# Two-pass normalised-adjacency kernel: buffer-free semaphores given a starting credit, waits renumbered, and the output store's completion awaited on the issuing engine

A Trainium2 kernel in raw Bass, reviewed for correctness before it was run.

## The reference

~~~python
import numpy as np
import jax
import jax.numpy as jnp
def _softmax(x, axis=-1):
    return jax.nn.softmax(x, axis=axis)
def _gelu(x):
    return jax.nn.gelu(x, approximate=True)
def _silu(x):
    return jax.nn.silu(x)
def _sigmoid(x):
    return jax.nn.sigmoid(x)
def _layernorm(x, axis=-1, eps=1e-05):
    m = jnp.mean(x, axis=axis, keepdims=True)
    v = jnp.var(x, axis=axis, keepdims=True)
    return (x - m) / jnp.sqrt(v + eps)
def _scatter_add(tgt, idx, src, axis=0):
    return tgt.at[idx].add(src)
def _segment_sum(src, seg, n):
    return jax.ops.segment_sum(src, seg, n)
kernel_name = 'mk_adj_preln_d1_adj_r2_415518'
def setup_inputs(seed: int=0):
    np.random.seed(seed)
    _w = jnp.asarray
    def _rec_inputs():
        import jax
        import jax.numpy as jnp
        _gk = jax.random.key(seed)
        x = -0.0005207 + 1.001 * jax.random.normal(jax.random.fold_in(_gk, 1), (8192, 256), jnp.float32)
        _a = jax.random.bernoulli(jax.random.fold_in(_gk, 2), 0.000976562, (8192, 8192))
        _a = jnp.logical_or(_a, jnp.eye(8192, dtype=bool))
        _af = _a.astype(jnp.float32)
        _af = _af * jax.random.uniform(jax.random.fold_in(_gk, 3), (8192, 8192), jnp.float32, 0.05, 1)
        adj = _af
        return (x, adj)
    x, adj = _rec_inputs()
    def _L0_gnn_setup():
        import jax, jax.numpy as jnp
        import numpy as np
        N = 2048
        IN_F = 256
        OUT_F = 256
        key = jax.random.key(seed)
        k1, k2, k3, k4 = jax.random.split(key, 4)
        x = jax.random.normal(k1, (N, IN_F), dtype=jnp.float32)
        adj = jax.random.uniform(k2, (N, N), dtype=jnp.float32)
        bound = 1.0 / np.sqrt(IN_F)
        W = jax.random.uniform(k3, (OUT_F, IN_F), minval=-bound, maxval=bound, dtype=jnp.float32)
        b = jax.random.uniform(k4, (OUT_F,), minval=-bound, maxval=bound, dtype=jnp.float32)
        return {'x': x, 'adj': adj, 'W': W, 'b': b}
    _L0_gnn_all = _L0_gnn_setup()
    _L0_gnn_in = {k: v for k, v in _L0_gnn_all.items() if k in ('W', 'b')}
    del _L0_gnn_all
    return {'x': x, 'adj': adj, 'L0_gnn_W': _L0_gnn_in['W'], 'L0_gnn_b': _L0_gnn_in['b']}
def reference(x, adj, L0_gnn_W, L0_gnn_b):
    import jax
    import jax.numpy as jnp
    def _L0_gnn_ref(x, adj, W, b):
        import jax, jax.numpy as jnp
        import numpy as np
        N = 2048
        IN_F = 256
        OUT_F = 256
        adj_hat = adj + jnp.eye(adj.shape[0], dtype=adj.dtype)
        d = 1.0 / jnp.sqrt(adj_hat.sum(axis=1))
        norm_adj = d[:, None] * adj_hat * d[None, :]
        h = norm_adj @ x
        return h @ W.T + b
    h = jnp.maximum(_layernorm(x, axis=-1), 0.0)
    x = x + _L0_gnn_ref(h, adj, L0_gnn_W, L0_gnn_b)
    return x
_drawn_inputs = setup_inputs
def setup_inputs(seed=0):
    import zlib
    import numpy as np
    out = dict(_drawn_inputs(seed))
    spreads = {}
    factors = {}
    for name, (base, spread) in spreads.items():
        noise = np.random.default_rng([zlib.crc32(name.encode()), seed]).standard_normal(out[name].shape)
        drawn = base * np.exp(spread * noise) if base else spread * noise
        out[name] = jnp.asarray(drawn.astype(out[name].dtype))
    for name, factor in factors.items():
        out[name] = (out[name] * factor).astype(out[name].dtype)
    return out
~~~

## The kernel before

This version passed the check below.

~~~python
from contextlib import ExitStack
import concourse.bass as bass
from concourse import mybir
P = 128
N = 8192
F = 256
R = 512
C = R // P
BLOCKS = N // R
GROUP = 4
GROUPS = BLOCKS // GROUP
BODY = 4
AHEAD = C * BODY
ROW_BODIES = BLOCKS // BODY
LN_EPS = 1e-5
GW = 2 * F + 2
SUMMED = F + 2
SUM4, MIX4, MUL4 = "NNNN", "TNTN", "TTTT"
PASS1_LOOPS = [[(SUM4, 2), (SUM4, 2)], [(MIX4, 2), (SUM4, 2)], [(MIX4, 2), (MIX4, 2)], [(MIX4, 2), (MUL4, 2)]]
class Phase:
    def __init__(self, second, group, loops, bodies_before, t_before, rows_before, acc_before):
        self.second, self.group, self.loops = second, group, loops
        self.row0 = GROUP * group
        self.bodies = sum(n for _, n in loops)
        self.t_units = sum(kind.count("T") * n for kind, n in loops)
        self.n_units = sum(kind.count("N") * n for kind, n in loops)
        self.t_first = GROUP * group if second else 0
        self.n_first = GROUP * group
        self.bodies_before, self.t_before = bodies_before, t_before
        self.rows_before, self.acc_before = rows_before, acc_before
    def parts(self):
        body = t = n = 0
        for kind, count in self.loops:
            yield kind, count, body, t, n
            body += count
            t += count * kind.count("T")
            n += count * kind.count("N")
def phases():
    found, bodies, t, rows, acc = [], 0, 0, 0, 0
    plans = [(False, g, PASS1_LOOPS[g]) for g in range(GROUPS)]
    plans += [(True, g, [(MUL4, GROUPS - g)]) for g in range(GROUPS)]
    for second, g, loops in plans:
        ph = Phase(second, g, loops, bodies, t, rows, acc)
        found.append(ph)
        bodies += GROUP * ph.bodies
        t += GROUP * ph.t_units
        rows += GROUP
        acc += GROUP if ph.t_units else 0
    return found
def gnn_kernel(nc, x_rows, adj_t, adj_n, w_t, bias, out_rows):
    f32, f32r = mybir.dt.float32, mybir.dt.float32r
    ALU, ACT, AX = mybir.AluOpType, mybir.ActivationFunctionType, mybir.AxisListType.X
    PHASES = phases()
    FIRST, SECOND = PHASES[:GROUPS], PHASES[GROUPS:]
    base_dram = nc.dram_tensor("base_dram", (BLOCKS, P, C, F), f32)
    ctx = ExitStack()
    with ctx:
        def sb(name, shape, dt=f32):
            return ctx.enter_context(nc.sbuf_tensor(name, shape, dt))
        def pb(name, shape):
            return ctx.enter_context(nc.psum_tensor(name, shape, f32))
        def sem(name):
            return ctx.enter_context(nc.semaphore(name))
        G = sb("G", [P, N // P, GW], f32r)
        raw = [sb(f"raw{s}", [P, C, R]) for s in range(BODY)]
        a_hi = sb("a_hi", [P, C, R], f32r)
        a_lo = sb("a_lo", [P, C, R], f32r)
        wt = sb("wt", [P, 2, F])
        bias_all = sb("bias_all", [P, F])
        ident = sb("ident", [P, P])
        zeros = sb("zeros", [P, P], f32r)
        minus_half = sb("minus_half", [P, C])
        x_in = sb("x_in", [P, C, F])
        x_bias = sb("x_bias", [P, C, F])
        h = sb("h", [P, C, F])
        h_t = sb("h_t", [P, 2, R])
        stats = sb("stats", [P, C, 6])
        meanvar = sb("meanvar", [P, C, 2])
        var_eps = sb("var_eps", [P, C])
        rstd = sb("rstd", [P, C])
        newton = sb("newton", [P, C])
        sums = sb("sums", [P, C, BLOCKS])
        total = sb("total", [P, C])
        total2 = sb("total2", [P, C])
        d_all = sb("d_all", [P, N // P])
        part = sb("part", [P, C, SUMMED])
        g_all = sb("g_all", [P, C, F])
        base_in = x_in
        scaled = h
        result = g_all
        acc = pb("acc", [P, C, 512])
        tr_ps = pb("tr_ps", [P, 2, 512])
        g_ps = pb("g_ps", [P, 2, 512])
        raw_in = [sem(f"raw_in{s}") for s in range(BODY)]
        act_done = sem("act_done")
        dve_done = sem("dve_done")
        tile_used = sem("tile_used")
        const_in = sem("const_in")
        ident0 = sem("ident0")
        const_ready = sem("const_ready")
        x_here = sem("x_here")
        x_free = sem("x_free")
        stats_ready = sem("stats_ready")
        pool_step = sem("pool_step")
        h_ready = sem("h_ready")
        tr_ready = sem("tr_ready")
        ht_ready = sem("ht_ready")
        g_ready = sem("g_ready")
        g_used = sem("g_used")
        act_sums = sem("act_sums")
        sums_free = sem("sums_free")
        total_ready = sem("total_ready")
        d_ready = sem("d_ready")
        dve_step = sem("dve_step")
        G_ready = sem("G_ready")
        base_ready = sem("base_ready")
        base_stored = sem("base_stored")
        base_here = sem("base_here")
        acc_free = sem("acc_free")
        scaled_ready = sem("scaled_ready")
        out_ready = sem("out_ready")
        out_stored = sem("out_stored")
        pool_gate = sem("pool_gate")
        dve_gate = sem("dve_gate")
        def gate(eng, signal):
            eng.sem_inc(signal, 1)
        block = ctx.enter_context(nc.Block())
        @block.sync
        def _(sp):
            sp.dma_start(wt[:, :, :], w_t).then_inc(const_in, 16)
            sp.dma_start(bias_all[:, :], bias[0:1, :].broadcast_to([P, F])).then_inc(const_in, 16)
            def load(ph, row, kind, body, t0, n0, i):
                t, n = t0 + i * kind.count("T"), n0 + i * kind.count("N")
                for s, what in enumerate(kind):
                    unit = BODY * body + s
                    sp.wait_ge(act_done, C * unit + C)
                    sp.wait_ge(dve_done, C * unit + C)
                    if what == "T":
                        src = adj_t[bass.ds(ph.row0 + row, 1), bass.ds(ph.t_first + t, 1), :, :, :]
                        t = t + 1
                    else:
                        src = adj_n[bass.ds(ph.row0 + row, 1), bass.ds(ph.n_first + n, 1), :, :, :]
                        n = n + 1
                    sp.dma_start(raw[s][:, :, :], src.rearrange("a b p c j -> (a b p) c j")).then_inc(raw_in[s], 16)
            for ph in PHASES:
                with sp.Fori(0, GROUP) as row:
                    if not ph.second:
                        sp.wait_ge(x_free, ph.rows_before + row)
                        sp.dma_start(x_in[:, :, :], x_rows[bass.ds(ph.row0 + row, 1), :, :, :].rearrange(
                            "a p c f -> (a p) c f")).then_inc(x_here, 16)
                    for kind, count, body0, t0, n0 in ph.parts():
                        with sp.Fori(0, count) as i:
                            load(ph, row, kind, ph.bodies_before + ph.bodies * row + body0 + i, t0, n0, i)
        @block.gpsimd
        def _(pool):
            pool.memset(ident[:, :], 0.0).then_inc(ident0, 1)
            pool.memset(minus_half[:, :], -0.5)
            pool.memset(zeros[:, :].bitcast(f32), 0.0)
            pool.memset(G[:, :, F:F + 2].bitcast(f32), 1.0)
            pool.wait_ge(ident0, 1)
            pool.affine_select(out=ident[:, :], in_=ident[:, :], compare_op=ALU.not_equal, fill=1.0, base=0,
                               pattern=[[-1, P]], channel_multiplier=1).then_inc(const_ready, 1)
            pool.wait_ge(const_ready, 1)
            pool.wait_ge(const_in, 32)
            STEPS = 10
            def rsqrt(step, out, v):
                step(pool.tensor_tensor(out, v, minus_half[:, :], ALU.pow))
                step(pool.tensor_tensor(newton[:, :], out, out, ALU.mult))
                step(pool.tensor_tensor(newton[:, :], newton[:, :], v, ALU.mult))
                step(pool.tensor_scalar(newton[:, :], newton[:, :], -0.5, 1.5, ALU.mult, ALU.add))
                return pool.tensor_tensor(out, out, newton[:, :], ALU.mult)
            for ph in FIRST:
                with pool.Fori(0, GROUP) as row:
                    done = [0]
                    at = ph.rows_before + row
                    def step(ins):
                        done[0] += 1
                        ins.then_inc(pool_step, 1)
                        pool.wait_ge(pool_step, at * STEPS + done[0])
                        gate(pool, pool_gate)
                    pool.wait_ge(stats_ready, at + 1)
                    gate(pool, pool_gate)
                    step(pool.tensor_scalar(var_eps[:, :], meanvar[:, :, 1], LN_EPS, None, ALU.add))
                    step(rsqrt(step, rstd[:, :], var_eps[:, :]))
                    for c in range(C):
                        last = pool.tensor_scalar(h[:, c, :], x_in[:, c, :], meanvar[:, c, 0:1], rstd[:, c:c + 1],
                                                  ALU.subtract, ALU.mult)
                    last.then_inc(h_ready, 1)
                    bias_c = bias_all[:, :].rearrange("p (a f) -> p a f", a=1).broadcast_to([P, C, F])
                    pool.tensor_tensor(x_bias[:, :, :], x_in[:, :, :], bias_c, ALU.add).then_inc(x_free, 1)
                    pool.wait_ge(total_ready, at + 1)
                    rsqrt(step, total2[:, :], total[:, :]).then_inc(d_ready, 1)
                    assert done[0] == STEPS
                    pool.wait_ge(base_ready, at + 1)
                    gate(pool, pool_gate)
                    pool.dma_start(base_dram[bass.ds(at, 1), :, :, :].rearrange("a p c f -> (a p) c f"),
                                   x_bias[:, :, :]).then_inc(base_stored, 16)
                    pool.wait_ge(base_stored, 16 * at + 16)
            for ph in SECOND:
                with pool.Fori(0, GROUP) as row:
                    at = ph.row0 + row
                    pool.wait_ge(out_ready, at)
                    gate(pool, pool_gate)
                    pool.dma_start(base_in[:, :, :], base_dram[bass.ds(at, 1), :, :, :].rearrange(
                        "a p c f -> (a p) c f")).then_inc(base_here, 16)
                    pool.wait_ge(out_ready, at + 1)
                    gate(pool, pool_gate)
                    pool.dma_start(out_rows[bass.ds(at, 1), :, :, :].rearrange("a p c f -> (a p) c f"),
                                   result[:, :, :]).then_inc(out_stored, 16)
            pool.wait_ge(out_stored, 16 * BLOCKS)
        @block.scalar
        def _(act):
            act.sem_inc(act_done, AHEAD)
            def units(ph, row, kind, body, t0, n0, i):
                t = ph.t_before + ph.t_units * row + t0 + i * kind.count("T")
                n = n0 + i * kind.count("N")
                for s, what in enumerate(kind):
                    act.wait_ge(raw_in[s], 16 * (body + 1))
                    if what == "T":
                        for b in range(C):
                            act.wait_ge(tile_used, C * t + b + 1)
                            nc.scalar.copy(a_hi[:, b, :], raw[s][:, b, :]).then_inc(act_done, 1)
                        t = t + 1
                    else:
                        for c in range(C // 2):
                            nc.scalar.activation(raw[s][:, c, :], raw[s][:, c, :], ACT.Copy,
                                                 accum_out=sums[:, c, bass.ds(n, 1)]).then_inc(act_done, 2)
                        n = n + 1
            for ph in FIRST:
                with act.Fori(0, GROUP) as row:
                    at = ph.rows_before + row
                    for k, (kind, count, body0, t0, n0) in enumerate(ph.parts()):
                        if n0 == 0 and "N" in kind:
                            act.wait_ge(sums_free, at)
                        with act.Fori(0, count) as i:
                            units(ph, row, kind, ph.bodies_before + ph.bodies * row + body0 + i, t0, n0, i)
                        if k == 0:
                            act.wait_ge(tr_ready, at + 1)
                            nc.scalar.activation(h_t[:, 0, :], tr_ps[:, 0, :], ACT.Relu)
                            nc.scalar.activation(h_t[:, 1, :], tr_ps[:, 1, :], ACT.Relu).then_inc(ht_ready, 1)
            for ph in SECOND:
                with act.Fori(0, GROUP) as row:
                    at = ph.row0 + row
                    for kind, count, body0, t0, n0 in ph.parts():
                        with act.Fori(0, count) as i:
                            units(ph, row, kind, ph.bodies_before + ph.bodies * row + body0 + i, t0, n0, i)
                    act.wait_ge(tile_used, C * (ph.t_before + ph.t_units * (row + 1)) + C)
                    act.wait_ge(out_ready, at)
                    for c in range(C):
                        nc.scalar.activation(scaled[:, c, :], acc[:, c, F:2 * F], ACT.Copy,
                                             scale=d_all[:, bass.ds(C * at + c, 1)]).then_inc(scaled_ready, 1)
        @block.vector
        def _(dve):
            dve.sem_inc(dve_done, AHEAD)
            dve.sem_inc(acc_free, C)
            def steps(ph):
                return 3 if ph.t_units else 2
            def steps_before(ph):
                return GROUP * sum(steps(p) for p in FIRST[:ph.group])
            def units(ph, row, kind, body, t0, n0, i):
                n = n0 + i * kind.count("N")
                for s, what in enumerate(kind):
                    if what == "T":
                        for b in range(C):
                            dve.wait_ge(act_done, AHEAD + C * (BODY * body + s) + b + 1)
                            nc.vector.tensor_tensor(a_lo[:, b, :], raw[s][:, b, :], a_hi[:, b, :].bitcast(f32),
                                                    ALU.subtract).then_inc(dve_done, 1)
                    else:
                        dve.wait_ge(raw_in[s], 16 * (body + 1))
                        nc.vector.tensor_reduce(sums[:, C // 2:C, bass.ds(n, 1)], raw[s][:, C // 2:C, :], AX,
                                                ALU.add).then_inc(dve_done, C)
                        n = n + 1
            for ph in FIRST:
                with dve.Fori(0, GROUP) as row:
                    done = [0]
                    at = ph.rows_before + row
                    def step(ins):
                        done[0] += 1
                        ins.then_inc(dve_step, 1)
                        dve.wait_ge(dve_step, steps_before(ph) + row * steps(ph) + done[0])
                    dve.wait_ge(x_here, 16 * at + 16)
                    for c in range(C):
                        last = nc.vector.bn_stats(stats[:, c, :], x_in[:, c, :])
                    step(last)
                    gate(dve, dve_gate)
                    for c in range(C):
                        last = nc.vector.bn_aggr(meanvar[:, c, :], stats[:, c, :])
                    last.then_inc(stats_ready, 1)
                    for kind, count, body0, t0, n0 in ph.parts():
                        with dve.Fori(0, count) as i:
                            units(ph, row, kind, ph.bodies_before + ph.bodies * row + body0 + i, t0, n0, i)
                    row_done = AHEAD + C * BODY * (ph.bodies_before + ph.bodies * (row + 1))
                    dve.wait_ge(act_done, row_done)
                    dve.wait_ge(dve_done, row_done)
                    nc.vector.tensor_reduce(total[:, :], sums[:, :, 0:ph.n_units], AX, ALU.add).then_inc(sums_free, 1)
                    dve.wait_ge(sums_free, at + 1)
                    if ph.t_units:
                        dve.wait_ge(tile_used, C * (ph.t_before + ph.t_units * (row + 1)) + C)
                        for c in range(C):
                            nc.vector.tensor_copy(part[:, c, :], acc[:, c, 0:SUMMED]).then_inc(acc_free, 1)
                        dve.wait_ge(acc_free, C * (ph.acc_before + row + 2))
                        nc.vector.scalar_tensor_tensor(out=total[:, :], in0=part[:, :, F], scalar=1.0,
                                                       in1=total[:, :], op0=ALU.add, op1=ALU.add).then_inc(total_ready, 1)
                    else:
                        nc.vector.tensor_scalar(total[:, :], total[:, :], 1.0, None, ALU.add).then_inc(total_ready, 1)
                    dve.wait_ge(d_ready, at + 1)
                    step(nc.vector.tensor_copy(d_all[:, bass.ds(C * at, C)], total2[:, :]))
                    dve.wait_ge(g_ready, at + 1)
                    for c in range(C):
                        g_c = g_ps[:, c // 2, F * (c % 2):F * (c % 2) + F]
                        nc.vector.tensor_scalar(g_all[:, c, :], g_c, total2[:, c:c + 1], None, ALU.mult)
                        last = nc.vector.tensor_scalar(G[:, bass.ds(C * at + c, 1), 0:F], g_c, total2[:, c:c + 1], None, ALU.mult)
                    last.then_inc(g_used, 1)
                    dve.wait_ge(g_used, at + 1)
                    nc.vector.tensor_tensor(G[:, bass.ds(C * at, C), F + 2:GW], g_all[:, :, :],
                                            G[:, bass.ds(C * at, C), 0:F].bitcast(f32), ALU.subtract).then_inc(G_ready, 1)
                    if ph.t_units:
                        step(nc.vector.tensor_tensor(g_all[:, :, :], g_all[:, :, :], part[:, :, 0:F], ALU.add))
                    dve.wait_ge(x_free, at + 1)
                    for c in range(C):
                        last = nc.vector.scalar_tensor_tensor(out=x_bias[:, c, :], in0=g_all[:, c, :],
                                                              scalar=total2[:, c:c + 1], in1=x_bias[:, c, :],
                                                              op0=ALU.mult, op1=ALU.add)
                    last.then_inc(base_ready, 1)
                    assert done[0] == steps(ph)
            for ph in SECOND:
                with dve.Fori(0, GROUP) as row:
                    at = ph.row0 + row
                    for kind, count, body0, t0, n0 in ph.parts():
                        with dve.Fori(0, count) as i:
                            units(ph, row, kind, ph.bodies_before + ph.bodies * row + body0 + i, t0, n0, i)
                    dve.wait_ge(base_here, 16 * at + 16)
                    for c in range(C):
                        dve.wait_ge(scaled_ready, C * at + c + 1)
                        nc.vector.scalar_tensor_tensor(out=scaled[:, c, :], in0=acc[:, c, 0:F],
                                                       scalar=d_all[:, bass.ds(C * at + c, 1)], in1=scaled[:, c, :],
                                                       op0=ALU.mult, op1=ALU.add).then_inc(acc_free, 1)
                    dve.wait_ge(acc_free, C * (ph.acc_before + row + 2))
                    dve.wait_ge(out_stored, 16 * at)
                    nc.vector.tensor_tensor(result[:, :, :], scaled[:, :, :], base_in[:, :, :],
                                            ALU.add).then_inc(out_ready, 1)
        @block.tensor
        def _(pe):
            pe.sem_inc(tile_used, C)
            pe.wait_ge(const_ready, 1)
            pe.wait_ge(const_in, 32)
            def products(ph, kind, body, t0, i):
                t = t0 + i * kind.count("T")
                for s in [s for s, what in enumerate(kind) if what == "T"]:
                    for b in range(C):
                        k = C * (ph.t_first + t) + b
                        pe.wait_ge(dve_done, AHEAD + C * (BODY * body + s) + b + 1)
                        for c in range(C):
                            hi = a_hi[:, b, P * c:P * c + P]
                            lo = a_lo[:, b, P * c:P * c + P]
                            if ph.second:
                                Gk = G[:, bass.ds(k, 1), :]
                                pe_mm(acc[:, c, 0:F], hi, Gk[:, :, 0:F])
                                pe_mm(acc[:, c, F:2 * F], hi, Gk[:, :, F + 2:GW])
                                last = pe_mm(acc[:, c, 0:F], lo, Gk[:, :, 0:F])
                            else:
                                Gk = G[:, bass.ds(k, 1), :]
                                pe_mm(acc[:, c, 0:SUMMED], hi, Gk[:, :, 0:SUMMED])
                                pe_mm(acc[:, c, 0:F], hi, Gk[:, :, F + 2:GW])
                                last = pe_mm(acc[:, c, 0:SUMMED], lo, Gk[:, :, 0:SUMMED])
                        last.then_inc(tile_used, 1)
                    t = t + 1
                return last
            def pe_mm(out, stationary, moving, start=False):
                return nc.tensor.matmul(out, stationary, moving, start=start, stop=False, skip_group_check=True)
            def open_banks(count):
                for c in range(C):
                    pe.wait_ge(acc_free, count + c + 1)
                    pe_mm(acc[:, c, 0:2], zeros[:, :], zeros[:, 0:2], start=True)
            for ph in FIRST:
                with pe.Fori(0, GROUP) as row:
                    at = ph.rows_before + row
                    pe.wait_ge(h_ready, at + 1)
                    for k in range(2):
                        for c in range(C):
                            last = nc.tensor.transpose(tr_ps[:, k, P * c:P * c + P], h[:, c, P * k:P * k + P], ident[:, :])
                    last.then_inc(tr_ready, 1)
                    if ph.t_units:
                        open_banks(C * (ph.acc_before + row))
                        if ph.group:
                            pe.wait_ge(G_ready, GROUP * ph.group)
                    parts = list(ph.parts())
                    for j, (kind, count, body0, t0, n0) in enumerate(parts):
                        if "T" in kind:
                            with pe.Fori(0, count) as i:
                                products(ph, kind, ph.bodies_before + ph.bodies * row + body0 + i, t0, i)
                        if j == 0:
                            pe.wait_ge(ht_ready, at + 1)
                            pe.wait_ge(g_used, at)
                            for c in range(C):
                                for k in range(2):
                                    last = nc.tensor.matmul(g_ps[:, c // 2, F * (c % 2):F * (c % 2) + F],
                                                            h_t[:, k, P * c:P * c + P], wt[:, k, :],
                                                            start=(k == 0), stop=(k == 1))
                            last.then_inc(g_ready, 1)
            pe.wait_ge(G_ready, BLOCKS)
            for ph in SECOND:
                with pe.Fori(0, GROUP) as row:
                    open_banks(C * (ph.acc_before + row))
                    for kind, count, body0, t0, n0 in ph.parts():
                        with pe.Fori(0, count) as i:
                            products(ph, kind, ph.bodies_before + ph.bodies * row + body0 + i, t0, i)
def kernel(x, adj, L0_gnn_W, L0_gnn_b):
    import numpy as np
    import concourse.bacc as bacc
    from concourse.bass_utils import run_bass_kernel_spmd
    x, adj = np.asarray(x), np.asarray(adj)
    W, b = np.asarray(L0_gnn_W), np.asarray(L0_gnn_b)
    x_rows = np.ascontiguousarray(x.reshape(BLOCKS, C, P, F).transpose(0, 2, 1, 3))
    adj_t = np.ascontiguousarray(adj.reshape(BLOCKS, R, BLOCKS, C, P).transpose(0, 2, 4, 3, 1))
    adj_n = np.ascontiguousarray(adj.reshape(BLOCKS, C, P, BLOCKS, R).transpose(0, 3, 2, 1, 4))
    w_t = np.ascontiguousarray(W.T.reshape(2, P, F).transpose(1, 0, 2))
    bias = np.ascontiguousarray(b.reshape(1, F))
    given = {"x_rows": x_rows, "adj_t": adj_t, "adj_n": adj_n, "w_t": w_t, "bias": bias}
    nc = bacc.Bacc("TRN2", target_bir_lowering=False, num_devices=1)
    args = [nc.dram_tensor(name, a.shape, mybir.dt.from_np(a.dtype), kind="ExternalInput").ap()
            for name, a in given.items()]
    out = nc.dram_tensor("out_rows", x_rows.shape, mybir.dt.float32, kind="ExternalOutput").ap()
    gnn_kernel(nc, *args, out)
    r = run_bass_kernel_spmd(nc, [given], core_ids=[0])
    got = r.results[0]["out_rows"]
    return np.ascontiguousarray(got.transpose(0, 2, 1, 3).reshape(N, F))
~~~

## The change

The kernel adds a graph layer on a pre-normalised input to the input itself, streaming the adjacency in two passes and keeping the scaled features in SBUF as a high and a low part. This version gives `x_free`, `g_used`, `sums_free` and `out_ready` one credit at the start of the Vector program, as `act_done`, `dve_done`, `tile_used` and `acc_free` already have. Every wait on them rises by one, so no first trip waits for the value zero. The output store is now awaited by GpSimd at the end of each row, and the Vector engine learns that `result` is free through `base_here`.

~~~diff
--- before.py
+++ after.py
@@ -144,9 +144,9 @@
                     sp.dma_start(raw[s][:, :, :], src.rearrange("a b p c j -> (a b p) c j")).then_inc(raw_in[s], 16)
             for ph in PHASES:
                 with sp.Fori(0, GROUP) as row:
                     if not ph.second:
-                        sp.wait_ge(x_free, ph.rows_before + row)
+                        sp.wait_ge(x_free, ph.rows_before + row + 1)
                         sp.dma_start(x_in[:, :, :], x_rows[bass.ds(ph.row0 + row, 1), :, :, :].rearrange(
                             "a p c f -> (a p) c f")).then_inc(x_here, 16)
                     for kind, count, body0, t0, n0 in ph.parts():
                         with sp.Fori(0, count) as i:
@@ -198,17 +198,17 @@
                     pool.wait_ge(base_stored, 16 * at + 16)
             for ph in SECOND:
                 with pool.Fori(0, GROUP) as row:
                     at = ph.row0 + row
-                    pool.wait_ge(out_ready, at)
+                    pool.wait_ge(out_ready, at + 1)
                     gate(pool, pool_gate)
                     pool.dma_start(base_in[:, :, :], base_dram[bass.ds(at, 1), :, :, :].rearrange(
                         "a p c f -> (a p) c f")).then_inc(base_here, 16)
-                    pool.wait_ge(out_ready, at + 1)
+                    pool.wait_ge(out_ready, at + 2)
                     gate(pool, pool_gate)
                     pool.dma_start(out_rows[bass.ds(at, 1), :, :, :].rearrange("a p c f -> (a p) c f"),
                                    result[:, :, :]).then_inc(out_stored, 16)
-            pool.wait_ge(out_stored, 16 * BLOCKS)
+                    pool.wait_ge(out_stored, 16 * at + 16)
         @block.scalar
         def _(act):
             act.sem_inc(act_done, AHEAD)
             def units(ph, row, kind, body, t0, n0, i):
@@ -230,9 +230,9 @@
                 with act.Fori(0, GROUP) as row:
                     at = ph.rows_before + row
                     for k, (kind, count, body0, t0, n0) in enumerate(ph.parts()):
                         if n0 == 0 and "N" in kind:
-                            act.wait_ge(sums_free, at)
+                            act.wait_ge(sums_free, at + 1)
                         with act.Fori(0, count) as i:
                             units(ph, row, kind, ph.bodies_before + ph.bodies * row + body0 + i, t0, n0, i)
                         if k == 0:
                             act.wait_ge(tr_ready, at + 1)
@@ -244,16 +244,18 @@
                     for kind, count, body0, t0, n0 in ph.parts():
                         with act.Fori(0, count) as i:
                             units(ph, row, kind, ph.bodies_before + ph.bodies * row + body0 + i, t0, n0, i)
                     act.wait_ge(tile_used, C * (ph.t_before + ph.t_units * (row + 1)) + C)
-                    act.wait_ge(out_ready, at)
+                    act.wait_ge(out_ready, at + 1)
                     for c in range(C):
                         nc.scalar.activation(scaled[:, c, :], acc[:, c, F:2 * F], ACT.Copy,
                                              scale=d_all[:, bass.ds(C * at + c, 1)]).then_inc(scaled_ready, 1)
         @block.vector
         def _(dve):
             dve.sem_inc(dve_done, AHEAD)
             dve.sem_inc(acc_free, C)
+            for buffer_free in (x_free, g_used, sums_free, out_ready):
+                dve.sem_inc(buffer_free, 1)
             def steps(ph):
                 return 3 if ph.t_units else 2
             def steps_before(ph):
                 return GROUP * sum(steps(p) for p in FIRST[:ph.group])
@@ -292,9 +294,9 @@
                     row_done = AHEAD + C * BODY * (ph.bodies_before + ph.bodies * (row + 1))
                     dve.wait_ge(act_done, row_done)
                     dve.wait_ge(dve_done, row_done)
                     nc.vector.tensor_reduce(total[:, :], sums[:, :, 0:ph.n_units], AX, ALU.add).then_inc(sums_free, 1)
-                    dve.wait_ge(sums_free, at + 1)
+                    dve.wait_ge(sums_free, at + 2)
                     if ph.t_units:
                         dve.wait_ge(tile_used, C * (ph.t_before + ph.t_units * (row + 1)) + C)
                         for c in range(C):
                             nc.vector.tensor_copy(part[:, c, :], acc[:, c, 0:SUMMED]).then_inc(acc_free, 1)
@@ -310,14 +312,14 @@
                         g_c = g_ps[:, c // 2, F * (c % 2):F * (c % 2) + F]
                         nc.vector.tensor_scalar(g_all[:, c, :], g_c, total2[:, c:c + 1], None, ALU.mult)
                         last = nc.vector.tensor_scalar(G[:, bass.ds(C * at + c, 1), 0:F], g_c, total2[:, c:c + 1], None, ALU.mult)
                     last.then_inc(g_used, 1)
-                    dve.wait_ge(g_used, at + 1)
+                    dve.wait_ge(g_used, at + 2)
                     nc.vector.tensor_tensor(G[:, bass.ds(C * at, C), F + 2:GW], g_all[:, :, :],
                                             G[:, bass.ds(C * at, C), 0:F].bitcast(f32), ALU.subtract).then_inc(G_ready, 1)
                     if ph.t_units:
                         step(nc.vector.tensor_tensor(g_all[:, :, :], g_all[:, :, :], part[:, :, 0:F], ALU.add))
-                    dve.wait_ge(x_free, at + 1)
+                    dve.wait_ge(x_free, at + 2)
                     for c in range(C):
                         last = nc.vector.scalar_tensor_tensor(out=x_bias[:, c, :], in0=g_all[:, c, :],
                                                               scalar=total2[:, c:c + 1], in1=x_bias[:, c, :],
                                                               op0=ALU.mult, op1=ALU.add)
@@ -335,9 +337,8 @@
                         nc.vector.scalar_tensor_tensor(out=scaled[:, c, :], in0=acc[:, c, 0:F],
                                                        scalar=d_all[:, bass.ds(C * at + c, 1)], in1=scaled[:, c, :],
                                                        op0=ALU.mult, op1=ALU.add).then_inc(acc_free, 1)
                     dve.wait_ge(acc_free, C * (ph.acc_before + row + 2))
-                    dve.wait_ge(out_stored, 16 * at)
                     nc.vector.tensor_tensor(result[:, :, :], scaled[:, :, :], base_in[:, :, :],
                                             ALU.add).then_inc(out_ready, 1)
         @block.tensor
         def _(pe):
@@ -390,9 +391,9 @@
                             with pe.Fori(0, count) as i:
                                 products(ph, kind, ph.bodies_before + ph.bodies * row + body0 + i, t0, i)
                         if j == 0:
                             pe.wait_ge(ht_ready, at + 1)
-                            pe.wait_ge(g_used, at)
+                            pe.wait_ge(g_used, at + 1)
                             for c in range(C):
                                 for k in range(2):
                                     last = nc.tensor.matmul(g_ps[:, c // 2, F * (c % 2):F * (c % 2) + F],
                                                             h_t[:, k, P * c:P * c + P], wt[:, k, :],
~~~

## The check

The check is the build for the chip, then a run in the instruction-level simulator with its race detector on. The run must end, and the outputs must be finite and agree with the reference within bounds. The ways it can end:

A. it passes
B. a data race: two accesses to the same memory (SBUF, PSUM or DRAM) that nothing orders, a PSUM bank conflict among them
C. a semaphore race: a wait that different increments can meet, or an increment or clear that is not ordered with a wait and can change what the wait sees
D. deadlock or hang: instructions wait on each other for ever, whether the build finds the cycle, the simulator stops, or the run times out
E. NaN or inf turns up in an output or on the way
F. wrong values: finite, but they differ from the reference by more than the check allows
G. a read of memory that was never written or still holds another tile's data, or an access out of bounds
H. the build refuses the kernel: no space, an operand or instruction that the hardware rules do not allow, or a check of the builder such as low-precision accumulation
I. the chip stops the program with an error

## The review, before the run

The diff touches only synchronisation. Shapes, operands, arithmetic and DMA patterns are as in the version that passed. What can break is a count that is off by one, a lost ordering on `result`, or an increment that is not ordered with a wait.

**Renumbered counts** (`at` runs 0 to 15 in both passes)
- `x_free`: Vector gives 1 and GpSimd adds 1 per row. SP waits `ph.rows_before + row + 1`, so row 0 is met by the credit and row r by r releases. Vector waits `at + 2`, the credit plus rows 0..at. Both are exact.
- `g_used`: only Vector increments it. PE waits `at + 1` before refilling `g_ps`. Vector waits `at + 2` after its own row's increment. Exact.
- `sums_free`: only Vector increments it. Act waits `at + 1` where `n0 == 0 and "N" in kind`. The first part of each first-pass plan is `NNNN` or `TNTN`, so the wait happens once per row. Vector waits `at + 2` after its reduction. Exact.
- `out_ready`: only Vector increments it. GpSimd waits `at + 1` before loading `base_in` and `at + 2` before storing. Act waits `at + 1` before writing `scaled`. Exact.

No wait on these four semaphores is left at the old number.

**Lost wait on `result`.** Vector no longer executes `dve.wait_ge(out_stored, 16 * at)`. The store of row at-1 reads `g_all`, and row at overwrites it.
- The new chain starts when the store completes and GpSimd passes `pool.wait_ge(out_stored, 16 * at + 16)` at the end of row at-1.
- GpSimd then issues row at's `base_in` load, which raises `base_here`. Vector passes `dve.wait_ge(base_here, 16 * at + 16)` before its `tensor_tensor` into `result`.
- Only one base load is in flight at a time, so the 16s cannot mix. The chain crosses phase boundaries because GpSimd runs the phases in program order.
- The last row's store is awaited inside the loop, so dropping the trailing wait loses nothing.

**Two incrementers on `x_free`.** This place deserves the least trust. The older credits are given by the engine that later increments the same semaphore. Here Vector gives the credit and GpSimd the rest.
- GpSimd's first increment follows `stats_ready`, which Vector raises after the credit in its own program. It also follows `x_here`, hence SP's first wait. Only the credit can meet SP's wait for 1.
- GpSimd's increment in row at+1 needs `stats_ready` at+2. Vector raises that after its own `x_free` wait of row at and after the `x_here` that follows SP's wait. All increments and waits are therefore ordered.
- It would fail only under a rule of one incrementing engine per semaphore, which nothing shown states.

**Other increments against waits**
- The next `g_used` increment follows `g_ready`, hence PE's wait.
- The next `sums_free` increment follows the row's full `act_done`, hence Act's wait.
- The next `out_ready` increment follows `base_here` and `scaled_ready`, hence the GpSimd and Act waits.

**Deadlock.** Vector issues the credits before any wait. GpSimd now stalls on its own store before the next base load, but that store needs nothing further. Vector's subtractions for the next row proceed meanwhile and stop at `base_here`, which follows. There is no cycle.

**Aliases**
- `base_in = x_in`: the load of row at+1 follows `out_ready` at `at + 2`, so Vector has read the old data.
- `scaled = h`: Act's `at + 1` covers Vector's read in row at-1. In second-pass row 0, the earlier `tr_ready` wait covers PE's reads of `h`.
- `result = g_all`: the first second-pass write follows Vector's own last use, as before.

**Build.** The changes add a few register expressions of a form already used. A wait at the end of a loop body already appears as `pool.wait_ge(base_stored, 16 * at + 16)`.

**PSUM and numerics.** Bank ownership, opening matmuls and arithmetic are unchanged.

Chances: A 88%, B 3%, C 4%, D 2%, E 0.5%, F 0.5%, G 0.5%, H 1%, I 0.5%.

Forecast: A

## The result

The version passed the check.

## Which parts matter

Each of these was run through the same check:

- the change without its part at lines 148 to 202 (from `sp.wait_ge(x_free, ph.rows_before + row)`) of the kernel before: failed with a data race ("RaceCondition: Single-core race (core 0) / WRITE(x_in) without proper synchronization with prior op READ(x_in) which is Pool instruction #22, but this WRITE is only synchronized with Pool instructions through #21. The current op is SDMA packets on HWDGE queue of SP (qSPDynamicHW) engines 0,1,2,3,4,5,6,7,8,9,10,11,12,13,14,15 (#19 on engine 0). / Prior Instruction I-1189 :  PL TensorTensor out=[dt.float32@x_bias_set:[[1024, 128], [1, 1024]]] in=[dt.float32@x_in_set:[[1024, 128], [1, 1024]], dt.float32@bias_all_set:[[256, 128], [0, 4], [1, 256]]] op=AluOpT")
- the change without its part at lines 206 to 210 (from `pool.wait_ge(out_ready, at + 1)`) of the kernel before: failed with a data race ("RaceCondition: Single-core race (core 0) / WRITE(g_all) without proper synchronization with prior op READ(g_all) that updates out_stored to 16, but this WRITE only waited on out_stored >= 0. The prior op is SDMA packets on SWDGE queue 0 (qPoolDynamic) engines 0,1,2,3,4,5,6,7,8,9,10,11,12,13,14,15 (#17 on engine 0). / Prior Instruction I-1502 :  PL DMACopy out=[dt.float32@out_rows_set:R[Pool_tmp_1497][[1024, 128], [1, 1024]], R64[Pool_bcreg1_lo:Pool_bcreg1_hi]] in=[dt.float32@g_all_set:[[1024, 128], [1, 1024]], R64[Pool_bcreg1_lo:Pool_bcreg1_hi]] queue=qP")
- the change without its part at lines 234 to 248 (from `act.wait_ge(sums_free, at)`) of the kernel before: failed with a data race ("RaceCondition: Single-core race (core 0) / WRITE(sums) without proper synchronization with prior op READ(sums) which is DVE instruction #25, but this WRITE is only synchronized with DVE instructions through #21. / Prior Instruction I-3121 : DVE TensorReduce wait:S[dve_done]>=R[DVE_tmp_3117] out=[dt.float32@total_set:[[4, 128], [1, 4]]] in=[dt.float32@sums_set:[[64, 128], [16, 4], [1, 16]]] op=AluOpType.add axis=AxisListType.X  update:S[sums_free]++1")

## Why

The change holds because each of the four semaphores gains exactly one credit, and every wait on it rises by exactly one. Vector gives the credits in `for buffer_free in (x_free, g_used, sums_free, out_ready):`, before any of its waits. A consumer left at its old number would have its wait met one row early.

**`x_in`.** SP now waits `sp.wait_ge(x_free, ph.rows_before + row + 1)`. For row 1 that is 2: the credit plus GpSimd's release after its `x_bias` add in row 0. The run without the part at lines 148 to 202 left this wait at the old number, so row 1 needed only 1, which the credit supplies. It failed with a data race on `x_in`. The prior read in the report is the Pool TensorTensor that writes `x_bias`, the instruction that carries the release. That part also holds GpSimd's `out_ready` wait before the base load, which this run did not test separately.

**`sums`.** Act waits `act.wait_ge(sums_free, at + 1)`, so row 1 needs the credit and Vector's first reduction. The run without the part at lines 234 to 248 failed with a data race: a write of `sums` not synchronised with a Vector TensorReduce that updates `sums_free`. That part also holds Act's `out_ready` wait, which this run did not test separately.

**`result`.** The store waits `pool.wait_ge(out_ready, at + 2)`: the credit and the results of rows 0 to `at`. GpSimd then waits `pool.wait_ge(out_stored, 16 * at + 16)` before it issues the next base load. Vector waits `dve.wait_ge(base_here, 16 * at + 16)` before it writes `result` again. This chain replaces the dropped `dve.wait_ge(out_stored, 16 * at)`.

The run without the part at lines 206 to 210 failed with a data race on `g_all`, the buffer behind `result`: a write against the read that raises `out_stored` to 16. That part covers two things, the store's wait and the move of the completion wait into the loop. With the store's wait at `at + 1`, the credit alone releases row 0's store, so row 0's own write already conflicts with it. The report therefore does not separate the early store from the missing completion wait.

**`g_ps`.** PE waits `pe.wait_ge(g_used, at + 1)`. At the old number the credit alone would meet row 1's wait. Row 1's matmuls also wait on `ht_ready`, which follows `tr_ready`, `h_ready` and row 1's `stats_ready`, and Vector raises that after its own `g_used` wait of row 0. By the code, that chain would still keep the refill behind Vector's reads. This is not run.

**Vector's own waits.** `dve.wait_ge(x_free, at + 2)`, `dve.wait_ge(sums_free, at + 2)` and `dve.wait_ge(g_used, at + 2)` each require the current row's increment. One less would be met by the credit and the earlier rows. This is not run.

**The credits themselves.** Without the `x_free` credit, SP would wait for 1 in row 0, Vector would wait for `x_here`, and GpSimd would wait for `stats_ready`, so no row would start. This is not run.

**Two incrementers on `x_free`.** Vector gives the credit and GpSimd the rest. GpSimd's first increment follows `stats_ready`, which Vector raises after the credit and after SP's first load. The pass shows that the check accepts this. It does not show whether the detector would accept two incrementers without such an order.

## On a chip

No run on a chip is shown, so the pass says nothing about real timing or about firmware. The new `result` chain depends on a full DMA count meaning that the transfer has finished, which the Trainium skill's page "DMA: Bandwidth & Descriptors" states. The code keeps one output store in flight at a time, so multiples of 16 on `out_stored` cannot mix.

## The review in hindsight

The forecast was right. Two steps decided it. The first was the renumbering by credit plus releases, which found that "No wait on these four semaphores is left at the old number." The three runs with a part left out each failed with a data race, on `x_in`, `g_all` and `sums`, so this was the right thing to count. The second was the chain from the store's completion through the base load to Vector's write, which accounted for the dropped `out_stored` wait.

There is one real gap. Under aliases the review covered `base_in = x_in` only for "the load of row at+1". The first base load of the second pass waits `pool.wait_ge(out_ready, at + 1)` with `at` 0, which the credit alone meets, so that wait orders the load after no read of `x_in`. What protects it is the last first-pass row. GpSimd's `pool.wait_ge(base_ready, at + 1)` follows Vector's work of that row, including its wait on `x_free`, and so follows the last reads of `x_in`. The answer was in the code, but the line was not quoted.

The 4% on a semaphore race was a fair reserve, and the review argued `x_free` by ordering rather than by assuming that the detector is lenient.

## What to carry to other kernels

When a semaphore gains a starting credit, list every wait on it and check that each rises by the same amount. A consumer left at the old number has its wait met one round early. Unless another chain orders it, it reuses the buffer too soon, and the three runs here that left such waits behind failed with data races on reused buffers. When a wait is dropped because another chain covers it, write out that chain from the completion to the next write; an output store's completion must still reach a compute engine that overwrites its source.
